# A change to a kernel

A Trainium2 kernel in raw Bass. Each change is traced through the code before it is run; then its result is given, and at the end why.

## The inputs

From the reference program:

~~~python
kernel_name = 'mk_gnn_preln_d2_gnn_r32_7ccac9'
~~~

The reference program's inputs, by name, type and shape:

~~~text
x: float32 [3125, 256]
src: int32 [50000]
dst: int32 [50000]
edge_attr_64: float32 [50000, 64]
edge_type_3: int32 [50000]
L0_gnn_W1: float32 [256, 576]
L0_gnn_b1: float32 [256]
L0_gnn_W2: float32 [256, 256]
L0_gnn_b2: float32 [256]
L0_gnn_W_ih: float32 [768, 256]
L0_gnn_b_ih: float32 [768]
L0_gnn_W_hh: float32 [768, 256]
L0_gnn_b_hh: float32 [768]
L1_gnn_Win: float32 [256, 256]
L1_gnn_b_in: float32 [256]
L1_gnn_Wq: float32 [3, 256, 256]
L1_gnn_bq: float32 [3, 256]
L1_gnn_Wk: float32 [3, 256, 256]
L1_gnn_bk: float32 [3, 256]
L1_gnn_Wv: float32 [3, 256, 256]
L1_gnn_bv: float32 [3, 256]
L1_gnn_Eemb: float32 [3, 3, 256]
L1_gnn_Wo: float32 [3, 256, 256]
L1_gnn_bo: float32 [3, 256]
L1_gnn_ln_g: float32 [3, 256]
L1_gnn_ln_b: float32 [3, 256]
L1_gnn_W1: float32 [256, 256]
L1_gnn_b1: float32 [256]
L1_gnn_W2: float32 [256, 256]
L1_gnn_b2: float32 [256]
~~~

## The kernel

This version passes the check below. Parts that the changes do not touch are left out, as marked.

~~~python
from contextlib import ExitStack
import concourse.bass as bass
from concourse import mybir
F32 = mybir.dt.float32
BF16 = mybir.dt.bfloat16
I32 = mybir.dt.int32
ALU = mybir.AluOpType
ACT = mybir.ActivationFunctionType
AX = mybir.AxisListType
P = 128
NODES, HID, EDGES, ATTR = 3125, 256, 50000, 64
HEADS, DH, LAYERS, TYPES = 4, 64, 3, 3
WIN = 16
WIN0 = 32
BLOCKS = 26
NPAD = BLOCKS * P
NWIN = NPAD // WIN
WPB = P // WIN
NWIN0, WPB0 = NWIN // 2, WPB // 2
RWIN = -(-NODES // WIN)
GT = 4
RING = 4
BODY = GT * RING
NEED = (EDGES + RWIN * (P - 1)) // P
ITERS = -(-NEED // BODY)
TILES = ITERS * BODY
TH = TILES // 2
GROUPS = TILES // GT
ROWS = TILES * P
COLS = 392
# ... lines 31 to 41 stand in the diff
PK = R_DST - R_OH
FAR = 1 << 22
NEGB = -(2.0 ** 100)
B_PREP, B_E0, B_N1 = 1, 2, 3
EPS = 1e-5
LIVE = -(-NODES // P)
PAIRS1 = -(-LIVE // 2)
OLD = 4
HTS = 4
def gnn(nc, a, out):
    ctx = ExitStack()
    with ctx:
# ... lines 54 to 61 left out
        rect = dram("edge_records", (ROWS, REC))
# ... lines 63 to 73 left out
        bigf = sb("big", [P, NWIN0 * SEG])
        big = bigf[:, 0:NWIN0 * HID].rearrange("p (v f) -> p v f", f=HID)
        work = sb("work", [P, NWIN0 * 96 + 5960])
        accr, node = work[:, 0:NWIN0 * 96], work[:, NWIN0 * 96:]
        ring = sb("ring", [P, BODY * 2 * HID])
        side = sb("side", [P, GT * HID])
        ident = sb("ident", [P, P])
        neg = sb("neg", [P, 4 * HEADS * WIN], BF16)
        wtab = sb("wtab", [P, TILES], I32)
        banks = [ctx.enter_context(nc.psum_tensor(f"bank{i}", [P, 512], F32)) for i in range(8)]
        def at(region, off, *shape, parts=P):
            n = 1
            for d in shape:
                n *= d
            v = region[0:parts, off:off + n]
            if len(shape) == 2:
                v = v.rearrange("p (a b) -> p a b", a=shape[0])
            elif len(shape) == 3:
                v = v.rearrange("p (a b c) -> p a b c", a=shape[0], b=shape[1])
            return v
# ... lines 94 to 96 left out
        def events(phase, words):
            return {w: sem(f"{phase}_{w}") for w in words.split()}
        block = ctx.enter_context(nc.Block())
        def need(eng, s, i, base, count, peeled=0):
# ... lines 101 to 103 left out
        def hold(eng):
            eng.sem_inc(entered, 1)
# ... lines 106 to 110 left out
        def pairs(eng, body):
            body(0)
            with eng.Fori(1, BLOCKS // 2) as i:
                body(i)
# ... lines 115 to 130 left out
        class Steps:
            def __init__(self, eng, s, n=0, per=0, base=0):
                self.eng, self.s, self.start, self.per, self.c = eng, s, n * per + base, per, 0
            def go(self, ins):
                ins.then_inc(self.s, 1)
                self.c += 1
            def wait(self):
                self.eng.wait_ge(self.s, self.start + self.c)
            def __call__(self, ins):
                self.go(ins)
                self.wait()
            def end(self):
                assert self.per in (0, self.c), (self.c, self.per)
                return self.c
# ... lines 145 to 148 left out
        win = accr[:, 0:392]
        loc = accr[:, 392:784]
        typ = accr[:, 784:1176]
        pen = accr[:, 1176:1568]
        dsti = accr[:, 1568:1960].bitcast(I32)
        srci = accr[:, 1960:2352].bitcast(I32)
# ... lines 155 to 179 stand in the diff
        stats1 = statistics(ring, 2048)
        stats2 = statistics(ring, 7680)
# ... lines 182 to 188 stand in the diff
        b2c = node[:, 5888:5890]
        wpq = at(node, 0, 2, 512)
        b1row = node[0:1, 1024:1536]
        xb = [node[:, 1536 + 256 * s:1792 + 256 * s] for s in range(2)]
        hb = [node[:, 2048 + 256 * s:2304 + 256 * s] for s in range(2)]
        hT = [at(node, 2560 + 256 * s, 2, P) for s in range(2)]
        hTf = [node[:, 2560 + 256 * s:2816 + 256 * s] for s in range(2)]
        qst = [node[:, 3072 + 256 * s:3328 + 256 * s] for s in range(2)]
        rec = [at(node, 512 * g, GT, REC) for g in range(RING)]
# ... lines 198 to 204 left out
        acc0 = bigf[96:128, :].rearrange("p (v f) -> p v f", f=SEG)
# ... lines 206 to 223 left out
        acc1 = work[:, 0:BLOCKS * 512].rearrange("p (b h n) -> p b h n", h=HEADS, n=P)
# ... lines 225 to 244 left out
        wo = at(ring, 0, HEADS, HID)
# ... lines 246 to 249 left out
        old = [at(ring, 1568 + 512 * s, 2, 2, P) for s in range(OLD)]
# ... lines 251 to 257 left out
        mst = [(at(ring, 7712 + 12 * s, 2, 6), at(ring, 7760 + 16 * s, 8, 2)) for s in range(OLD)]
        mwqf = node[:, E:E + 1024]
        mwq = mwqf.rearrange("p (k h m) -> p k h m", k=2, h=HEADS)
        mkv = [side[:, 512 * s:512 * (s + 1)] for s in range(2)]
        fw1, fw2 = at(node, E, 2, HID), at(node, E + 512, 2, HID)
        fb2 = ring[:, 5664:5920]
# ... lines 264 to 270 stand in the diff
        n0 = events("n0", "h hT_psum hT pq_psum pq")
        n0_x, n0_h, n0_hT, n0_q = (sems(f"n0_{w}", 2) for w in ("x", "hst", "hTst", "qst"))
        e0 = events("e0", "fold_psum fold T_psum T pre_psum pre act seg_psum added mask vstep")
        e0_rec, e0_store = (sems(f"e0_{w}", RING) for w in ("rec", "store"))
        packs = sems("packs", RING)
# ... lines 276 to 287 left out
        HALF = BLOCKS // 2
        UNITS = NWIN * HEADS - (HEADS - 1) * WPB
# ... lines 290 to 296 left out
        def stats_v(step, stats, var, root, n):
# ... lines 298 to 309 left out
            v.tensor_tensor(var_, t0, t1, ALU.add).then_inc(var, 1)
            v.wait_ge(root, n)
# ... lines 312 to 322 left out
        def stats_a(stats, var, root, n):
            nc.scalar.wait_ge(var, n)
            hold(nc.scalar)
            nc.scalar.activation(stats[1][:, 6, :], stats[1][:, 3, :], ACT.Sqrt).then_inc(root, 1)
        @block.sync
        def _(sp):
            def after(s, count):
                sp.wait_ge(s, count)
                hold(sp)
# ... lines 332 to 334 left out
            for v, w in ((srci, "src"), (dsti, "dst"), (typi, "typ")):
                sp.dma_start(v, a[w]).then_inc(pr["idx"], 16)
            sp.dma_start(xall, a["x"].rearrange("(b p) f -> p b f", p=P)).then_inc(pr["x"], 16)
            for v, w in ((wpq, "w_pq"), (b1row, "b1_row"), (w2n, "w2_n"), (b2c, "b2_c")):
                sp.dma_start(v, a[w]).then_inc(pr["weights"], 16)
            for half in range(4):
                sp.dma_start(wgate[:, half, :], a["w_gate"][:, half, :]).then_inc(pr["weights"], 16)
            def load_x_again(i):
# ... lines 343 to 366 stand in the diff
                if not isinstance(it, int):
                    after(e0["T_psum"], it * RING + (g + 1 - RING))
                    for z in range(2):
                        after(gathered[2 * g + z], it * 32)
                    after(e0["vstep"], it * RING + (g + 1 - RING))
# ... lines 372 to 374 left out
            def store_pack(it, g):
                after(e0_rec[g], it * 16 + 16)
                sp.dma_start(packd[bass.ds(it * RING + g, 1), :, :].rearrange("a p (k f) -> (a p) k f", k=GT),
                             rec[g][:, :, R_OH:R_DST]).then_inc(packs[g], 16)
# ... lines 379 to 436 left out
            def put_second(turn_, p):
                ws = slice(2 * p * WPB, (2 * p + len(live(p))) * WPB)
# ... lines 439 to 481 left out
            def output_loads(l):
                after(e1["o_psum"], l * TILES + (TILES - 2 * GT))
                for z in range(2):
                    sp.dma_start(ring[DH * z:DH * (z + 1), 0:1024], lay("w_o", l)).then_inc(layer_loads, 16)
                sp.dma_start(ring[0:DH, 1024:1040], lay("e_T", l)).then_inc(layer_loads, 16)
# ... lines 487 to 516 left out
            for p in range(PAIRS1):
                if p + OLD < PAIRS1:
                    load_old(LAYERS - 1, p + OLD)
                for b in live(p):
                    if b > 1:
                        after(fin["o"], b - 1)
                    sp.dma_start(fbase[b % 2], rows(based, b)).then_inc(f_in[b % 2], 16)
# ... lines 524 to 549 stand in the diff
                steps(pool.memset(recc[s], 0.0))
                steps(pool.memset(recc[s][:, :, R_CNT:R_CNT + 1], 1.0))
            pool.sem_inc(pr["cleared"], 1)
            all_rows = pool.to_reg(ROWS - 1)
            all_nodes = pool.to_reg(NPAD - 1)
            live_nodes = pool.to_reg(LIVE * P - 1)
# ... lines 556 to 576 stand in the diff
            def gather_rows(it):
                for g in range(RING):
                    pool.wait_ge(e0_rec[g], it * 16 + 16)
                    hold(pool)
                    for k in range(GT):
                        t = GT * g + k
                        if not isinstance(it, int) and k % 2 == 0:
                            pool.wait_ge(e0["pre"], it * (BODY // 2) + (t // 2 + 1 - BODY // 2))
                            hold(pool)
                        pool.indirect_dma_start(qg[t], None, qrows, bass.IndirectOffsetOnAxis(
                            ap=rec[g][:, k, R_DST:R_DST + 1].bitcast(I32), axis=0), bounds_check=all_nodes,
                            oob_is_err=False).then_inc(gathered[2 * g + k // 2], 16)
            bodies(pool, gather_rows)
            barrier(pool, B_E0)
            def store_x1(i):
                for s in range(2):
# ... lines 593 to 597 left out
                    pool.dma_start(cntd[:, bass.ds((i * 2 + s) * P, P)], cts[s]).then_inc(n1_out[s], 16)
            pairs(pool, store_x1)
            for s in range(2):
                pool.wait_ge(n1_out[s], 32 * HALF)
            barrier(pool, B_N1)
            def put_hidden(turn_, b):
                pool.wait_ge(mid["hT"], turn_ * LIVE + (b + 1))
# ... lines 605 to 613 left out
            for b in range(LIVE):
                pool.wait_ge(en["base"], b + 1)
                pool.dma_start(rows(based, b), ibase[b % 2]).then_inc(en_base[b % 2], 16)
                put_hidden(0, b)
                ws = slice(b * WPB, (b + 1 if b < LIVE - 1 else BLOCKS) * WPB)
# ... lines 619 to 627 left out
            def edges1(l):
                def gather_kv(it):
                    for g in range(RING):
                        pool.wait_ge(packs[g], (l * ITERS + (ITERS + it)) * 16 + 16)
                        hold(pool)
                        for k in range(GT):
# ... lines 634 to 637 left out
                            pool.indirect_dma_start(kv[t], None, kvrows, bass.IndirectOffsetOnAxis(
                                ap=index[g][:, k:k + 1].bitcast(I32), axis=0), bounds_check=live_nodes,
                                oob_is_err=False).then_inc(gathered[2 * g + k // 2], 16)
# ... lines 641 to 659 left out
        def _(act_):
# ... lines 661 to 663 left out
            def nodes0(i):
                for s in range(2):
                    b = i * 2 + s
                    act_.wait_ge(n0_x[s], i * 16 + 16)
                    need(act_, n0["hT_psum"], i, i * 2, s - 1)
                    need(act_, n0_h[s], i, 0, i * 16)
                    hold(act_)
                    sc_.activation(hb[s], xb[s], ACT.Relu, bias=stats0[1][:, 1, :][:, bass.ds(b, 1)],
                                   scale=stats0[1][:, 0, :][:, bass.ds(b, 1)]).then_inc(n0["h"], 1)
                    act_.wait_ge(n0["h"], i * 2 + (s + 1))
                    act_.dma_start(rows(h0d, b), hb[s]).then_inc(n0_h[s], 16)
                    act_.wait_ge(n0["hT_psum"], i * 2 + (s + 1))
                    need(act_, n0["pq_psum"], i, i * 2, s - 1)
                    need(act_, n0_hT[s], i, 0, i * 16)
                    hold(act_)
                    sc_.activation(hTf[s], banks[s][:, 0:256], ACT.Copy).then_inc(n0["hT"], 1)
                    act_.wait_ge(n0["hT"], i * 2 + (s + 1))
                    act_.dma_start(rows(h0Td, b), hTf[s]).then_inc(n0_hT[s], 16)
                    act_.wait_ge(n0["pq_psum"], i * 2 + (s + 1))
                    need(act_, n0_q[s], i, 0, i * 16)
                    hold(act_)
                    for w in range(WPB0):
                        sc_.activation(big[0:WIN0, bass.ds(b * WPB0 + w, 1), :].rearrange("p a n -> p (a n)"),
                                       banks[2 + s][WIN0 * w:WIN0 * (w + 1), 0:256], ACT.Copy).then_inc(n0["pq"], 1)
                    sc_.activation(qst[s], banks[2 + s][:, 256:512], ACT.Copy).then_inc(n0["pq"], 1)
                    act_.wait_ge(n0["pq"], (i * 2 + (s + 1)) * 5)
                    act_.dma_start(rows(qrows, b), qst[s]).then_inc(n0_q[s], 16)
# ... lines 691 to 701 left out
            def turned0(it, g):
                grp = it * RING + g
                act_.wait_ge(e0["T_psum"], grp + 1)
                if not (isinstance(it, int) and it == 0 and g < 2):
                    act_.wait_ge(e0["pre_psum"], (grp - 1) * 2)
                hold(act_)
                sc_.activation(lh[g % 2], banks[g % 2][0:R_CNT, :], ACT.Copy).then_inc(e0["T"], 1)
                if not (isinstance(it, int) and it == 0):
                    act_.wait_ge(e0_store[g], it * 32)
                hold(act_)
                sc_.activation(mk0[g], banks[g % 2][R_OH:R_CNT, :], ACT.Copy, scale=-1.0, bias=1.0
                               ).then_inc(e0["mask"], 1)
# ... lines 714 to 807 left out
            def root(l, p):
# ... lines 809 to 812 left out
            def norm(l, b):
# ... lines 814 to 820 left out
            def turned(l, b, last=False):
# ... lines 822 to 830 left out
                t.then_inc(mid["hT"], 1)
# ... lines 832 to 868 left out
                following(LAYERS - 1, b)
            hidden_relu(LIVE - 1)
        @block.vector
        def _(v):
# ... lines 873 to 899 stand in the diff
                    b = bass.ds(i * 2 + s, 1)
                    v.bn_stats(stats0[0][:, b, :].rearrange("p a c -> p (a c)"), xall[:, b, :].rearrange("p a f -> p (a f)")
                               ).then_inc(pr["x_read"], 1)
# ... lines 903 to 917 stand in the diff
                v.tensor_scalar(lemat[z], itile[0:NWIN // 2, :], tcol[z], None, ALU.is_ge).then_inc(pr["below"], 1)
            v.wait_ge(pr["win_psum"], 1)
            for z in range(2):
                step(v.tensor_scalar(wtab[:, z * TH:(z + 1) * TH], banks[6 + z][:, 0:TH], float(NWIN - 1), None,
                                     ALU.min))
            step(v.tensor_scalar(wtab0, wtab[0:1, :], 1, None, ALU.arith_shift_right))
# ... lines 924 to 1022 stand in the diff
                for k in range(GT):
                    if not (k == 0 and isinstance(grp, int) and grp == 0):
                        v.wait_ge(e0["added"], grp * GT + k)
                    hold(v)
                    v.tensor_tensor(acc0[:, bass.ds(ws[k], 1), :], acc0[:, bass.ds(ws[k], 1), :],
                                    sum_bank(g)[WIN0 * k:WIN0 * (k + 1), 0:SEG].unsqueeze(1), ALU.add
                                    ).then_inc(e0["added"], 1)
            def pre_add0(it, g, z):
                grp = it * RING + g
                v.wait_ge(e0["pre_psum"], grp * 2 + (z + 1))
# ... lines 1033 to 1038 left out
            def edges0(it):
                for g in range(RING):
                    pre_add0(it, g, 0)
                    early = isinstance(it, int) and it == 0 and g < 2
                    if not early:
                        ws = windows(mybir.EngineType.DVE, it * BODY + (g - 2) * GT, wtab0, NWIN0)
# ... lines 1045 to 1051 left out
                    v.tensor_copy(index0[g].unsqueeze(2).bitcast(I32), rec[g][:, :, R_DST:R_END].bitcast(I32)
                                  ).then_inc(e0["vstep"], 1)
# ... lines 1054 to 1056 left out
            for g in (RING - 2, RING - 1):
                ws = windows(mybir.EngineType.DVE, TILES + (g - RING) * GT, wtab0, NWIN0)
# ... lines 1059 to 1061 left out
            v.tensor_tensor(brz, brz, brzh, ALU.add).then_inc(n1["vstep"], 1)
            v.wait_ge(n1["vstep"], 1)
# ... lines 1064 to 1066 left out
                    st = Steps(v, n1["vstep"], b, 7, 1)
# ... lines 1068 to 1087 left out
            stats_v(Steps(v, n1["vstep"], 0, 0, 1 + 7 * BLOCKS), stats1, pr["var"], pr["root"], 2)
# ... lines 1089 to 1105 left out
            def base(b):
# ... lines 1107 to 1109 left out
                v.tensor_tensor(ibase[b % 2], ix[b % len(ix)], ih[b % 2], ALU.add).then_inc(en["base"], 1)
# ... lines 1111 to 1120 left out
            def edges1(l):
                def softmax_head(it, g):
# ... lines 1123 to 1129 left out
                    ws = None
                    if not (isinstance(it, int) and g < 2):
                        ws = windows(mybir.EngineType.DVE, it * BODY + (g - 2) * GT, wtab[32:33, :], UNITS)
# ... lines 1133 to 1178 left out
                def group(it):
                    for g in range(RING):
                        ws = softmax_head(it, g)
                        softmax_tail(it, g, ws)
                bodies(v, group)
                for g in (RING - 2, RING - 1):
                    t = TILES + (g - RING) * GT
                    ws = windows(mybir.EngineType.DVE, t, wtab[32:33, :], UNITS)
# ... lines 1187 to 1189 left out
            def variance(l, p):
                bst, st4 = mst[p % OLD]
                st, n = Steps(v, mid["vstat"], l, VSTAT, 2 * p + 12 * p), len(live(p))
                mean, var, t0, t1 = (st4[:, j, 0:n] for j in range(2, 6))
# ... lines 1194 to 1209 left out
                v.tensor_tensor(var, t0, t1, ALU.add).then_inc(mid["var"], 1)
                return st
            def scales(l, p, st):
                st4, n = mst[p % OLD][1], len(live(p))
                rstd, nmr, mean, var, t0, t1, root = (st4[:, j, 0:n] for j in range(7))
# ... lines 1215 to 1221 left out
                v.tensor_tensor(nmr, mean, rstd, ALU.mult).then_inc(mid["stat"], 1)
# ... lines 1223 to 1247 left out
            for p in range(PAIRS1):
                for b in live(p):
# ... lines 1250 to 1257 left out
                        v.wait_ge(f_out[b % 2], 16 * (b // 2))
                    sf = Steps(v, e1["vgroup"], b, 1, 3 * LAYERS * GROUPS)
                    sf(v.tensor_tensor(fo[b % 2], banks[7][:, 0:HID], fbase[b % 2], ALU.add))
                    v.tensor_tensor(fo[b % 2], fo[b % 2], fb2, ALU.add).then_inc(fin["o"], 1)
        @block.tensor
# ... lines 1263 to 1272 stand in the diff
            t.then_inc(pr["base_psum"], 1)
            pe.wait_ge(pr["below"], 2)
            for half in range(2):
                for z in range(2):
# ... lines 1277 to 1298 stand in the diff
                    for k in range(2):
                        mm(banks[2 * m + half][:, 0:n], w2n[:, k, P * m:P * (m + 1)],
                           wgate[:, k, 512 * half:512 * half + n], start=k == 0, stop=k == 1)
            for half, n in ((0, 512), (1, 256)):
                for k in range(2):
# ... lines 1304 to 1317 left out
            def pre0(it, g, ws):
                grp = it * RING + g
                pe.wait_ge(e0["T"], grp + 1)
                for z in range(2):
# ... lines 1322 to 1328 left out
                    t.then_inc(e0["pre_psum"], 1)
            def sums0(grp, g):
                pe.wait_ge(e0["act"], grp * 2 + 2)
                pe.wait_ge(e0["vstep"], grp + 1)
# ... lines 1333 to 1342 left out
            def edges0(it, more=True):
                for g in range(RING):
                    ws = windows(mybir.EngineType.PE, it * BODY + g * GT, wtab0, NWIN0)
# ... lines 1346 to 1448 left out
            def edges1(l):
# ... lines 1450 to 1490 left out
                def group(it, more=True):
                    for g in range(RING):
                        ws = windows(mybir.EngineType.PE, it * BODY + g * GT, wtab, NWIN)
# ... lines 1494 to 1507 left out
                messages(TILES - GT, GROUPS - 1, RING - 1)
            def output(l, p):
                q, n = p % OLD, len(live(p))
                pe.wait_ge(m_old[q], l * (32 * len(range(q, PAIRS1, OLD))) + 32 * (p // OLD + 1))
# ... lines 1512 to 1522 stand in the diff
                    t = mm(y, cc[q][:, P * j:P * (j + 1)], eb, start=False, stop=True)
                t.then_inc(mid["y"], 1)
            def opening(l):
                pe.wait_ge(layer_loads, (l + 1) * 96)
                pe.wait_ge(e1["added"], l * TILES + (TILES + 1))
# ... lines 1528 to 1530 left out
                mm(banks[7][0:4, 0:HID], ident[0:1, 0:4], borow, start=False, stop=True).then_inc(mid["eb_psum"], 1)
# ... lines 1532 to 1534 left out
            def turn_block(l, b):
                pe.wait_ge(mid["t"], l * LIVE + (b + 1))
                if b > 1:
                    pe.wait_ge(mid["hT"], (l + 1) * LIVE + (b - 1))
# ... lines 1539 to 1562 left out
            def first_layer(b):
                pe.wait_ge(mid["hT"], LAYERS * LIVE + (b + 1))
# ... lines 1565 to 1642 left out
~~~

## The check

Each version is built for the chip and then run in the instruction-level simulator with its race detector on. The run must end, and the outputs must be finite and agree with the reference within bounds. A version can fail by a data race, a semaphore race, a deadlock, NaN or inf, wrong values, a read of memory that it has not written, or a refusal by the build. The simulator fills memory that was never written with NaN and refuses most reads of bytes that still belong to an earlier tile.

## Change 1, to the kernel above

~~~diff
--- before.py
+++ after.py
@@ -31,11 +31,9 @@
 EPAD = P * COLS
 CH = 7
 CHUNKS = COLS // CH
-QC = 56
-NQ = COLS // QC
-WPP = 26
-PARTS = NWIN // WPP
-PAIRS = QC // (2 * CH)
+STREAMS = 4
+SCOLS = COLS // STREAMS
+TURNS = SCOLS // CH
 REC = 128
 R_OH0, R_ATTR, R_OH, R_CNT, R_DST, R_END = 0, 32, 96, 112, 116, 117
 SEG = HID + 4
@@ -155,25 +153,23 @@
         typi = accr[:, 2352:2744].bitcast(I32)
         pos = accr[:, 2744:3136]
         loc0 = accr[:, 3136:3528]
-        off, cnt, ntl, tbi, zrow = (accr[:, 3528 + NWIN * i:3528 + NWIN * (i + 1)] for i in range(5))
+        off = [accr[:, 3528 + NWIN * i:3528 + NWIN * (i + 1)] for i in range(STREAMS)]
+        ntl = accr[:, 4360:4360 + NWIN]
         toti = accr[:, 4568:4568 + NWIN].bitcast(I32)
-        PE1 = QC + 1
-        hot = at(accr, 4776, WPP, PE1)
-        hotf = accr[:, 4776:4776 + WPP * PE1]
-        run = at(accr, 6258, WPP, PE1)
-        runf = accr[:, 6258:6258 + WPP * PE1]
+        hot = [accr[:, 4776 + 728 * i:4776 + 728 * (i + 1)].bitcast(BF16).rearrange("p (c w) -> p c w", c=CH)
+               for i in range(STREAMS)]
+        chosen = [accr[:, 7688 + 104 * i:7688 + 104 * (i + 1)].bitcast(BF16) for i in range(STREAMS)]
+        upto = [accr[:, 8104 + NWIN * i:8104 + NWIN * (i + 1)] for i in range(STREAMS - 1)]
+        tbi, zrow = accr[:, 8728:8728 + NWIN], accr[:, 8936:8936 + NWIN]
+        winb, iwinb = accr[:, 2352:2548].bitcast(BF16), accr[:, 9144:9248].bitcast(BF16)
         low3 = accr[32:64, 6258:6258 + TILES].bitcast(I32)
         lemat = [accr[0:NWIN // 2, 4776 + TILES * z:4776 + TILES * (z + 1)] for z in range(2)]
-        keep = at(accr, 7740, WPP, PE1)
-        keepf = accr[:, 7740:7740 + WPP * PE1]
-        placed = accr[:, 9222:9278]
         iwin = accr[:, 9278:9278 + NWIN]
         slot = [accr[:, 9784 + 8 * s:9784 + 8 * s + CH].bitcast(I32) for s in range(2)]
         ni, na, nb = (accr[:, 9800 + 8 * i:9800 + 8 * i + CH].bitcast(I32) for i in range(3))
         tcol = [accr[0:NWIN // 2, 9824 + z:9825 + z] for z in range(2)]
         iloc = accr[:, 9832:9832 + WIN0]
         ityp = accr[:, 9864:9867]
-        prod = at(ring, BODY * HID - WPP * QC, WPP, QC)
         recc = [at(side, 0, CH, REC), at(ring, BODY * HID + 4 * 768, CH, REC)]
         xall = big[:, 0:BLOCKS, :]
         stats0 = statistics(node, 4224)
@@ -182,7 +178,8 @@
         itile = ring[:, BODY * REC:BODY * REC + TILES]
         index0 = [node[:, 5200 + GT * g:5200 + GT * (g + 1)] for g in range(RING)]
         wtab0 = node[0:1, 4608:4608 + TILES].bitcast(I32)
-        ones, before = node[:, 4096:4096 + P], node[:, 5216:5216 + P]
+        ones = node[:, 4096:4096 + P]
+        beforeb, afterb, onesb = (node[:, o:o + P // 2].bitcast(BF16) for o in (5216, 5280, 5892))
         blank = at(ring, 0, BODY, REC)
         wgate = at(ring, BODY * HID, 4, 768)
         w2n = at(node, 5376, 2, HID)
@@ -264,7 +261,7 @@
         fuT = [at(ring, 4640 + HID * s, 2, P) for s in range(2)]
         fbase = [side[:, HID * s:HID * (s + 1)] for s in range(2)]
         fo = [side[:, 512 + HID * s:512 + HID * (s + 1)] for s in range(2)]
-        pr = events("pr", "consts idx weights x x_read var root norm cnt pre_psum tile_base base_psum below win_psum "
+        pr = events("pr", "consts idx weights x x_read var root norm hot hot_free rank_psum pos tile_base base_psum below win_psum "
                           "blank cleared rec pool vstep rstep")
         gathered = sems("gathered", 2 * RING)
         pr_attr, pr_scat = sems("pr_attr", 2), sems("pr_scat", 2)
@@ -343,24 +340,25 @@
                 for s in range(2):
                     need_sp(n0["h"], i, i * 2, s - 1)
                     sp.dma_start(xb[s], rows(a["x"], i * 2 + s)).then_inc(n0_x[s], 16)
-            def load_attr(i):
-                for s in range(2):
-                    if isinstance(i, int):
+            def load_attr(m):
+                for s in range(STREAMS):
+                    z = s % 2
+                    if isinstance(m, int) and m == 0 and s < 2:
                         after(pr["cleared"], 1)
                     else:
-                        after(pr_scat[s], i * (16 * CH))
-                    sp.dma_start(recc[s][:, :, R_ATTR:R_ATTR + ATTR], a["attr"].rearrange("(p c) f -> p c f", p=P)[
-                        :, bass.ds(i * (2 * CH) + s * CH, CH), :]).then_inc(pr_attr[s], 16)
+                        after(pr_scat[z], m * (2 * 16 * CH) + s // 2 * (16 * CH))
+                    sp.dma_start(recc[z][:, :, R_ATTR:R_ATTR + ATTR], a["attr"].rearrange("(p c) f -> p c f", p=P)[
+                        :, bass.ds(m * CH + s * SCOLS, CH), :]).then_inc(pr_attr[z], 16)
             load_attr(0)
             after(pr["x_read"], BLOCKS)
             sp.dma_start(big[R_ATTR:R_ATTR + ATTR, :, :], a["w1_attr"].unsqueeze(1).broadcast_to([ATTR, NWIN0, HID])
                          ).then_inc(pr["weights"], 16)
             load_x_again(0)
-            with sp.Fori(1, HALF) as i:
-                load_attr(i)
-                load_x_again(i)
-            with sp.Fori(HALF, CHUNKS // 2) as i:
-                load_attr(i)
+            with sp.Fori(1, HALF) as m:
+                load_attr(m)
+                load_x_again(m)
+            for m in range(HALF, TURNS):
+                load_attr(m)
             after(pr["weights"], 144)
             barrier(sp, B_PREP)
             def load_records(it, g):
@@ -524,26 +522,26 @@
         @block.gpsimd
         def _(pool):
             steps = Steps(pool, pr["pool"])
-            for m in (ident, before, ones):
-                last = pool.memset(m[:, :], 1.0 if m is ones else 0.0)
-                steps(last)
+            for mat in (ident, beforeb, afterb, ones, onesb):
+                steps(pool.memset(mat[:, :], 1.0 if mat is ones or mat is onesb else 0.0))
             steps(pool.affine_select(out=ident[:, :], in_=ident[:, :], compare_op=ALU.not_equal, fill=1.0, base=0,
                                      pattern=[[-1, P]], channel_multiplier=1))
-            steps(pool.affine_select(out=before[:, :], in_=before[:, :], compare_op=ALU.is_ge, fill=1.0, base=0,
+            steps(pool.affine_select(out=beforeb[:, :], in_=beforeb[:, :], compare_op=ALU.is_ge, fill=1.0, base=0,
                                      pattern=[[-1, P]], channel_multiplier=1))
+            steps(pool.affine_select(out=afterb[:, :], in_=afterb[:, :], compare_op=ALU.is_gt, fill=1.0, base=0,
+                                     pattern=[[1, P]], channel_multiplier=-1))
+            for v, n in ((iwin, NWIN), (iloc, WIN0), (ityp, TYPES), (itile, TILES)):
+                steps(pool.iota(v, pattern=[[1, n]], base=0, channel_multiplier=0,
+                                allow_small_or_imprecise_dtypes=True))
+            steps(pool.memset(zrow, 0.0))
+            pool.sem_inc(pr["consts"], 1)
             steps(pool.memset(neg[:, :], 0.0))
             steps(pool.affine_select(out=neg[:, :].rearrange("p (c n) -> p c n", n=WIN),
                                      in_=neg[:, :].rearrange("p (c n) -> p c n", n=WIN),
                                      compare_op=ALU.not_equal, fill=NEGB, base=0, pattern=[[0, 16], [-1, WIN]],
                                      channel_multiplier=1))
-            for v, n in ((iwin, NWIN), (iloc, WIN0), (ityp, TYPES), (itile, TILES)):
-                steps(pool.iota(v, pattern=[[1, n]], base=0, channel_multiplier=0,
-                                allow_small_or_imprecise_dtypes=True))
-            for v, val in ((keepf, 1.0), (zrow, 0.0), (pos, 0.0)):
-                steps(pool.memset(v, val))
-            steps(pool.memset(keep[:, :, 0:1], 0.0))
-            pool.sem_inc(pr["consts"], 1)
             steps(pool.memset(ring[:, 8064:8192], 0.0))
+            steps(pool.memset(ring[:, BODY * REC + TILES:BODY * HID], 0.0))
             steps(pool.memset(blank[:, :, :], 0.0))
             steps(pool.memset(blank[:, :, R_DST:R_DST + 1].bitcast(I32), FAR))
             for s in range(2):
@@ -556,21 +554,21 @@
             with pool.Fori(0, ITERS) as i:
                 pool.dma_start(rect[bass.ds(i * (BODY * P), BODY * P), :].rearrange("(p k) f -> p k f", k=BODY),
                                blank).then_inc(pr["blank"], 16)
-            pool.wait_ge(pr["x_read"], BLOCKS)
-            steps(pool.memset(acc0, 0.0))
+            steps(pool.memset(bigf[96:128, BLOCKS * HID:], 0.0))
             pool.wait_ge(pr["blank"], 16 * ITERS)
-            def scatter(i):
-                for s in range(2):
-                    pool.wait_ge(pr["rec"], i * 2 + (s + 1))
-                    pool.wait_ge(pr_attr[s], i * 16 + 16)
+            def scatter(m):
+                for s in range(STREAMS):
+                    z = s % 2
+                    pool.wait_ge(pr["rec"], m * STREAMS + (s + 1))
+                    pool.wait_ge(pr_attr[z], m * 32 + (s // 2 * 16 + 16))
                     hold(pool)
                     for j in range(CH):
-                        pool.indirect_dma_start(rect, bass.IndirectOffsetOnAxis(ap=slot[s][:, j:j + 1], axis=0),
-                                                recc[s][:, j, :], None, bounds_check=all_rows, oob_is_err=False
-                                                ).then_inc(pr_scat[s], 16)
+                        pool.indirect_dma_start(rect, bass.IndirectOffsetOnAxis(ap=slot[z][:, j:j + 1], axis=0),
+                                                recc[z][:, j, :], None, bounds_check=all_rows, oob_is_err=False
+                                                ).then_inc(pr_scat[z], 16)
             scatter(0)
-            with pool.Fori(1, CHUNKS // 2) as i:
-                scatter(i)
+            with pool.Fori(1, TURNS) as m:
+                scatter(m)
             for s in range(2):
                 pool.wait_ge(pr_scat[s], 16 * CH * (CHUNKS // 2))
             barrier(pool, B_PREP)
@@ -873,27 +871,95 @@
             step = Steps(v, pr["vstep"])
             v.wait_ge(pr["idx"], 48)
             v.wait_ge(pr["consts"], 1)
-            hits = [hotf[:, 0:COLS], runf[:, 0:COLS]]
-            scratch = hits[0].bitcast(I32)
+            scratch = accr[:, 4776:4776 + COLS].bitcast(I32)
             step(v.tensor_scalar(scratch, srci, 4, None, ALU.arith_shift_right))
             step(v.tensor_copy(win, scratch))
+            step(v.tensor_copy(typ, typi))
+            step(v.tensor_copy(winb, win))
+            step(v.tensor_copy(iwinb, iwin))
             step(v.tensor_scalar(scratch, srci, WIN - 1, None, ALU.bitwise_and))
             step(v.tensor_copy(loc, scratch))
             step(v.tensor_scalar(scratch, srci, WIN0 - 1, None, ALU.bitwise_and))
             step(v.tensor_copy(loc0, scratch))
-            step(v.tensor_copy(typ, typi))
             step(v.tensor_scalar(pen, win, 0.0, float(FAR), ALU.is_lt, ALU.mult))
-            step(v.tensor_scalar(pen, pen, -1.0, None, ALU.add))
-            v.sem_inc(pr["cnt"], 2)
-            with v.Fori(0, NWIN // 2) as i:
-                for s in range(2):
-                    w = bass.ds(i * 2 + s, 1)
-                    v.wait_ge(pr["cnt"], i * 2 + (s + 1))
-                    v.tensor_scalar(hits[s], win, iwin[:, w], 0.0, ALU.is_equal, ALU.add,
-                                    accum_out=cnt[:, w]).then_inc(pr["cnt"], 1)
-            v.wait_ge(pr["cnt"], NWIN + 2)
-            hold(v)
+            def one_hots(m, s):
+                v.tensor_tensor(hot[s], winb[:, bass.ds(m * CH + s * SCOLS, CH)].unsqueeze(2)
+                                .broadcast_to([P, CH, NWIN]), iwinb.unsqueeze(1).broadcast_to([P, CH, NWIN]),
+                                ALU.is_equal).then_inc(pr["hot"], 1)
+            for s in range(STREAMS):
+                one_hots(0, s)
+            with v.Fori(1, TURNS) as m:
+                for s in range(STREAMS):
+                    v.wait_ge(pr["hot_free"], m * STREAMS + (s + 1 - STREAMS))
+                    hold(v)
+                    one_hots(m, s)
+            v.wait_ge(pr["hot_free"], TURNS * STREAMS)
+            totals = [banks[4 + s][:, 0:NWIN] for s in range(STREAMS)]
+            step(v.tensor_copy(upto[0], totals[0]))
+            step(v.tensor_tensor(upto[1], upto[0], totals[1], ALU.add))
+            step(v.tensor_tensor(upto[2], upto[1], totals[2], ALU.add))
+            step(v.tensor_tensor(ntl, upto[2], totals[3], ALU.add))
+            step(v.tensor_scalar(toti, ntl, float(P - 1), None, ALU.add))
+            step(v.tensor_scalar(toti, toti, 7, None, ALU.arith_shift_right))
+            step(v.tensor_copy(ntl, toti))
+            step(v.tensor_tensor_scan(tbi, ntl, zrow, 0.0, ALU.add, ALU.add))
+            step(v.tensor_tensor(off[0], tbi, ntl, ALU.subtract))
+            step(v.tensor_scalar(off[0], off[0], float(P), None, ALU.mult))
+            for s in range(STREAMS - 1):
+                step(v.tensor_tensor(off[s + 1], off[0], upto[s], ALU.add))
             v.sem_inc(pr["tile_base"], 1)
+            RECS = 10
+            def record(m, s):
+                z = s % 2
+                cols = bass.ds(m * CH + s * SCOLS, CH)
+                if isinstance(m, int) and m == 0 and s < 2:
+                    v.wait_ge(pr["cleared"], 1)
+                else:
+                    v.wait_ge(pr_scat[z], m * (2 * 16 * CH) + s // 2 * (16 * CH))
+                hold(v)
+                st = Steps(v, pr["rstep"], m * STREAMS + s, RECS)
+                def one_hot(first, n, l):
+                    st.go(v.tensor_tensor(recc[z][:, :, first:first + n],
+                                          l[:, cols].unsqueeze(2).broadcast_to([P, CH, n]),
+                                          iloc[:, 0:n].unsqueeze(1).broadcast_to([P, CH, n]), ALU.is_equal))
+                st.go(v.tensor_tensor(ni, pos[:, cols], pen[:, cols], ALU.add))
+                one_hot(R_OH0, WIN0, loc0)
+                st.wait()
+                st.go(v.tensor_scalar(na, ni, P - 1, 2, ALU.bitwise_and, ALU.arith_shift_left))
+                st.go(v.tensor_scalar(nb, ni, 7, GT - 1, ALU.arith_shift_right, ALU.bitwise_and))
+                one_hot(R_OH, WIN, loc)
+                st.wait()
+                st.go(v.tensor_tensor(na, na, nb, ALU.bitwise_or))
+                st.go(v.tensor_tensor(recc[z][:, :, R_CNT + 1:R_DST], typ[:, cols].unsqueeze(2)
+                                      .broadcast_to([P, CH, TYPES]),
+                                      ityp.unsqueeze(1).broadcast_to([P, CH, TYPES]), ALU.is_equal))
+                st.wait()
+                st.go(v.tensor_scalar(nb, ni, 9, 9, ALU.arith_shift_right, ALU.arith_shift_left))
+                st.go(v.tensor_copy(recc[z][:, :, R_DST:R_END].bitcast(I32), dsti[:, cols].unsqueeze(2)))
+                st.wait()
+                st.go(v.tensor_tensor(slot[z], na, nb, ALU.bitwise_or))
+                st.wait()
+                hold(v)
+                v.sem_inc(pr["rec"], 1)
+                assert st.end() == RECS
+            def turn_of_edges(m):
+                for s in range(STREAMS):
+                    v.wait_ge(pr["hot_free"], m * STREAMS + (s + 1 - STREAMS + TURNS * STREAMS))
+                    hold(v)
+                    one_hots(m, s)
+                for i in range(CH):
+                    for s in range(STREAMS):
+                        n = STREAMS * i + s
+                        v.wait_ge(pr["rank_psum"], m * (CH * STREAMS) + (n + 1))
+                        hold(v)
+                        v.scalar_tensor_tensor(chosen[s], hot[s][:, i, :], 1.0, banks[4 + s][:, 0:NWIN], ALU.mult,
+                                               ALU.mult, accum_out=pos[:, bass.ds(m * CH + (s * SCOLS + i), 1)]
+                                               ).then_inc(pr["pos"], 1)
+                v.wait_ge(pr["pos"], m * (CH * STREAMS) + CH * STREAMS)
+                hold(v)
+                for s in range(STREAMS):
+                    record(m, s)
+            turn_of_edges(0)
             v.wait_ge(pr["x"], 16)
             with v.Fori(0, BLOCKS // 2) as i:
                 for s in range(2):
@@ -903,15 +969,10 @@
             v.wait_ge(pr["x_read"], BLOCKS)
             stats_v(step, stats0, pr["var"], pr["root"], 1)
             v.sem_inc(pr["norm"], 1)
-            v.wait_ge(pr["pre_psum"], 1)
-            step(v.tensor_scalar(toti, banks[4][:, 256:256 + NWIN], float(P - 1), None, ALU.add))
-            step(v.tensor_scalar(toti, toti, 7, None, ALU.arith_shift_right))
-            step(v.tensor_copy(ntl, toti))
-            step(v.tensor_tensor_scan(tbi, ntl, zrow, 0.0, ALU.add, ALU.add))
-            v.sem_inc(pr["tile_base"], 1)
-            step(v.tensor_tensor(off, tbi, ntl, ALU.subtract))
-            step(v.tensor_scalar(off, off, float(P), None, ALU.mult))
-            step(v.tensor_tensor(off, off, banks[4][:, 0:NWIN], ALU.add))
+            step(v.memset(bigf[96:128, 0:BLOCKS * HID], 0.0))
+            with v.Fori(1, TURNS) as m:
+                turn_of_edges(m)
+            v.wait_ge(pr["hot_free"], 2 * TURNS * STREAMS)
             v.wait_ge(pr["base_psum"], 1)
             for z in range(2):
                 step(v.tensor_copy(tcol[z], banks[5][0:NWIN // 2, P * z:P * z + 1]))
@@ -924,99 +985,6 @@
             step(v.tensor_scalar(low3, wtab[32:64, :], WPB - 1, None, ALU.bitwise_and))
             step(v.tensor_scalar(wtab[32:64, :], wtab[32:64, :], 256 - WPB, 2, ALU.bitwise_and, ALU.arith_shift_left))
             step(v.tensor_tensor(wtab[32:64, :], wtab[32:64, :], low3, ALU.bitwise_or))
-            RANK = 7
-            class Rank:
-                def __init__(self, q, j, n):
-                    self.st = Steps(v, pr["vstep"], n, RANK, rank_start)
-                    self.cols, self.ws = bass.ds(q * QC, QC), bass.ds(j * WPP, WPP)
-                def offsets(self):
-                    self.st.go(v.tensor_copy(hot[:, :, 0:1], off[:, self.ws].unsqueeze(2)))
-                def compare(self):
-                    self.st.wait()
-                    self.st.go(v.tensor_tensor(
-                        hot[:, :, 1:PE1], win[:, self.cols].unsqueeze(1).broadcast_to([P, WPP, QC]),
-                        iwin[:, self.ws].unsqueeze(2).broadcast_to([P, WPP, QC]), ALU.is_equal))
-                def count(self):
-                    self.st.wait()
-                    self.st.go(v.tensor_tensor_scan(runf, keepf, hotf, 0.0, ALU.mult, ALU.add))
-                def carry(self):
-                    self.st.wait()
-                    hold(v)
-                    self.st.go(v.tensor_copy(off[:, self.ws].unsqueeze(2), run[:, :, QC:PE1]))
-                def select(self):
-                    self.st.go(v.tensor_tensor(prod, run[:, :, 1:PE1], hot[:, :, 1:PE1], ALU.mult))
-                def reduce(self):
-                    self.st.wait()
-                    self.st.go(v.tensor_reduce(placed, prod.rearrange("p w c -> p c w"), AX.X, ALU.add))
-                def place(self):
-                    self.st.wait()
-                    self.st.go(v.tensor_tensor(pos[:, self.cols], pos[:, self.cols], placed, ALU.add))
-                    self.st.wait()
-                def whole(self):
-                    self.offsets(), self.compare(), self.count(), self.carry(), self.select(), self.reduce()
-                    self.place()
-            RECS = 10
-            def record(i, s, r=None):
-                cols = bass.ds(i * (2 * CH) + s * CH, CH)
-                if isinstance(i, int):
-                    v.wait_ge(pr["cleared"], 1)
-                else:
-                    v.wait_ge(pr_scat[s], i * (16 * CH))
-                st = Steps(v, pr["rstep"], i * 2 + s, RECS)
-                def one_hot(first, n, l):
-                    st.go(v.tensor_tensor(recc[s][:, :, first:first + n],
-                                          l[:, cols].unsqueeze(2).broadcast_to([P, CH, n]),
-                                          iloc[:, 0:n].unsqueeze(1).broadcast_to([P, CH, n]), ALU.is_equal))
-                if r:
-                    r.offsets()
-                st.go(v.tensor_tensor(ni, pos[:, cols], pen[:, cols], ALU.add))
-                if r:
-                    r.compare()
-                st.wait()
-                st.go(v.tensor_scalar(na, ni, P - 1, 2, ALU.bitwise_and, ALU.arith_shift_left))
-                st.go(v.tensor_scalar(nb, ni, 7, GT - 1, ALU.arith_shift_right, ALU.bitwise_and))
-                if r:
-                    r.count()
-                st.wait()
-                st.go(v.tensor_tensor(na, na, nb, ALU.bitwise_or))
-                one_hot(R_OH0, WIN0, loc0)
-                if r:
-                    r.carry()
-                    r.select()
-                st.wait()
-                st.go(v.tensor_scalar(nb, ni, 9, 9, ALU.arith_shift_right, ALU.arith_shift_left))
-                one_hot(R_OH, WIN, loc)
-                if r:
-                    r.reduce()
-                st.wait()
-                st.go(v.tensor_tensor(slot[s], na, nb, ALU.bitwise_or))
-                st.go(v.tensor_tensor(recc[s][:, :, R_CNT + 1:R_DST], typ[:, cols].unsqueeze(2)
-                                      .broadcast_to([P, CH, TYPES]),
-                                      ityp.unsqueeze(1).broadcast_to([P, CH, TYPES]), ALU.is_equal))
-                st.go(v.tensor_copy(recc[s][:, :, R_DST:R_END].bitcast(I32), dsti[:, cols].unsqueeze(2)))
-                st.wait()
-                hold(v)
-                v.sem_inc(pr["rec"], 1)
-                if r:
-                    r.place()
-            rank_start = step.c
-            hold(v)
-            with v.Fori(0, PARTS) as j:
-                Rank(0, j, j).whole()
-            assert PARTS == 2 * PAIRS
-            def chunk_pair(q, jj):
-                for s in range(2):
-                    part = jj * 2 + s
-                    record(q * PAIRS + jj, s, Rank(q + 1, part, (q + 1) * PARTS + part))
-            chunk_pair(0, 0)
-            with v.Fori(1, PAIRS) as jj:
-                chunk_pair(0, jj)
-            with v.Fori(1, NQ - 1) as q:
-                with v.Fori(0, PAIRS) as jj:
-                    chunk_pair(q, jj)
-            with v.Fori((NQ - 1) * PAIRS, CHUNKS // 2) as i:
-                for s in range(2):
-                    record(i, s)
             barrier(v, B_PREP)
             def add0(grp, ws, g):
                 v.wait_ge(e0["seg_psum"], grp + 1)
@@ -1263,10 +1231,66 @@
         def _(pe):
             mm = nc.tensor.matmul
             pe.wait_ge(pr["consts"], 1)
+            def counts(m, first=False, last=False):
+                for s in range(STREAMS):
+                    pe.wait_ge(pr["hot"], m * STREAMS + (s + 1))
+                    hold(pe)
+                    for i in range(CH):
+                        t = mm(banks[4 + s][:, 0:NWIN], onesb, hot[s][:, i, :], start=first and i == 0,
+                               stop=last and i == CH - 1)
+                    t.then_inc(pr["hot_free"], 1)
+            counts(0, first=True)
+            with pe.Fori(1, TURNS - 1) as m:
+                counts(m)
+            counts(TURNS - 1, last=True)
             pe.wait_ge(pr["tile_base"], 1)
-            mm(banks[4][:, 0:NWIN], before[:, :], cnt, start=True, stop=True)
-            mm(banks[4][:, 256:256 + NWIN], ones[:, :], cnt, start=True, stop=True).then_inc(pr["pre_psum"], 1)
-            pe.wait_ge(pr["tile_base"], 2)
+            for s in range(STREAMS):
+                mm(banks[4 + s][:, 0:NWIN], ident[:, :], off[s], start=True, stop=True)
+            def ranks(m, pieces=None):
+                def passed(i, s):
+                    pe.wait_ge(pr["pos"], m * (CH * STREAMS) + (STREAMS * i + s + 1))
+                    hold(pe)
+                    return mm(banks[4 + s][:, 0:NWIN], afterb, hot[s][:, i, :], start=False, stop=True,
+                              skip_group_check=True)
+                for i in range(CH):
+                    for s in range(STREAMS):
+                        if i == 0:
+                            pe.wait_ge(pr["hot"], m * STREAMS + (TURNS * STREAMS + s + 1))
+                            hold(pe)
+                        else:
+                            passed(i - 1, s)
+                        mm(banks[4 + s][:, 0:NWIN], beforeb, hot[s][:, i, :], start=False, stop=True,
+                           skip_group_check=True).then_inc(pr["rank_psum"], 1)
+                    if pieces:
+                        pieces(m - 1, i)
+                for s in range(STREAMS):
+                    passed(CH - 1, s).then_inc(pr["hot_free"], 1)
+            ranks(0)
+            pe.wait_ge(pr["weights"], 144)
+            def turned0(i, s):
+                pe.wait_ge(n0["h"], i * 2 + (s + 1))
+                hold(pe)
+                for k in range(2):
+                    t = nc.tensor.transpose(banks[s][:, P * k:P * (k + 1)], hb[s][:, P * k:P * (k + 1)],
+                                            ident[:, :])
+                t.then_inc(n0["hT_psum"], 1)
+            def rows0(i, s):
+                pe.wait_ge(n0["hT"], i * 2 + (s + 1))
+                if not isinstance(i, int):
+                    pe.wait_ge(n0["pq"], (i * 2 + (s - 1)) * 5)
+                hold(pe)
+                mm(banks[2 + s][:, :], hT[s][:, 0, :], wpq[:, 0, :], start=True, stop=False)
+                mm(banks[2 + s][:, :], hT[s][:, 1, :], wpq[:, 1, :], start=False, stop=False)
+                mm(banks[2 + s][:, :], ones[0:1, :], b1row, start=False, stop=True).then_inc(n0["pq_psum"], 1)
+            def node_piece(i, at_):
+                if at_ in (0, 3):
+                    turned0(i, at_ // 3)
+                elif at_ in (2, 5):
+                    rows0(i, at_ // 3)
+            assert TURNS == HALF + 1
+            ranks(1, lambda m, at_: node_piece(0, at_))
+            with pe.Fori(2, TURNS) as m:
+                ranks(m, node_piece)
             for z in range(2):
                 t = nc.tensor.transpose(banks[5][0:NWIN // 2, P * z:P * (z + 1)],
                                         tbi[:, NWIN // 2 * z:NWIN // 2 * (z + 1)], ident[:, :])
@@ -1277,22 +1301,6 @@
                     t = mm(banks[6 + half][:, 0:TH], ones[0:NWIN // 2, :], lemat[z][:, half * TH:(half + 1) * TH],
                            start=z == 0, stop=z == 1)
             t.then_inc(pr["win_psum"], 1)
-            pe.wait_ge(pr["weights"], 144)
-            def nodes0(i):
-                for s in range(2):
-                    b = i * 2 + s
-                    pe.wait_ge(n0["h"], b + 1)
-                    for k in range(2):
-                        t = nc.tensor.transpose(banks[s][:, P * k:P * (k + 1)], hb[s][:, P * k:P * (k + 1)],
-                                                ident[:, :])
-                    t.then_inc(n0["hT_psum"], 1)
-                    pe.wait_ge(n0["hT"], b + 1)
-                    if not isinstance(i, int):
-                        pe.wait_ge(n0["pq"], (i * 2 + (s - 1)) * 5)
-                    mm(banks[2 + s][:, :], hT[s][:, 0, :], wpq[:, 0, :], start=True, stop=False)
-                    mm(banks[2 + s][:, :], hT[s][:, 1, :], wpq[:, 1, :], start=False, stop=False)
-                    mm(banks[2 + s][:, :], ones[0:1, :], b1row, start=False, stop=True).then_inc(n0["pq_psum"], 1)
-            pairs(pe, nodes0)
             barrier(pe, B_PREP)
             for m in range(2):
                 for half, n in ((0, 512), (1, 256)):
@@ -1512,11 +1520,11 @@
                 hold(pe)
                 for j, b in enumerate(live(p)):
                     y = banks[2 + p % 4][:, HID * j:HID * (j + 1)]
+                    for k in range(2):
+                        mm(y[:, P * k:P * (k + 1)], old[q][:, j, k, :], ident[:, :], start=k == 0, stop=False,
+                           is_transpose=True)
                     for h in range(HEADS):
-                        mm(y, acc1[:, b, h, :], wo[:, h, :], start=h == 0,
-                           stop=False)
-                    for k in range(2):
-                        mm(y[:, P * k:P * (k + 1)], old[q][:, j, k, :], ident[:, :], start=False, stop=False)
+                        mm(y, acc1[:, b, h, :], wo[:, h, :], start=False, stop=False)
                     if p == 0 and j == 0:
                         pe.wait_ge(mid["eb"], l + 1)
                         hold(pe)
~~~

### Trace

1. Hunks in order.
   - Constants: QC/WPP/PARTS go; STREAMS=4, SCOLS=98, TURNS=14.
   - Layout in `accr`: new `off[4]`, `hot[4]`, `chosen`, `upto`, `winb`, `iwinb`; `prod`, `run`, `keep` go. In `node`: `beforeb`, `afterb`, `onesb`.
   - Semaphores `hot hot_free rank_psum pos` replace `cnt pre_psum`.
   - SP: `load_attr` takes four streams over two record buffers.
   - Pool: constants reordered, `consts` raised earlier, `x_read` wait dropped, memset of `acc0` split, scatter over four streams.
   - DVE: one-hots, totals, offsets, ranks, records; a memset of `bigf[96:128, 0:BLOCKS*HID]`.
   - PE: `counts`, `ranks`, node pieces interleaved; banks 4-7 for ranks, 0-3 for nodes.
   - `output`: two transposes open each accumulation group.

2. Layout. NWIN=208, NWIN0=104, so `accr` has 9984 columns. `off` is 3528..4360, `ntl` ..4568, `toti` ..4776, `hot` 4776+4*728=7688 (728 words = 1456 bf16 = 7*208), `chosen` ..8104, `upto` ..8728, `tbi` ..8936, `zrow` ..9144, `iwinb` ..9248, `iwin` from 9278. No overlap. `winb` (2352:2548) lies on `typi`; `step(v.tensor_copy(typ, typi))` completes first. With TILES=592, `lemat` (4776..5960) and `low3` (6258..6850) lie on `hot`, and are written after `v.wait_ge(pr["hot_free"], 2 * TURNS * STREAMS)`. In `node`, `beforeb` 5216..5280 and `afterb` ..5344 take the old `before`; `onesb` 5892..5956 is past `b2c` (5890) and inside 5960. Lines 198-204 are left out, so other views there are unseen.

3. Is bf16 exact here? Windows reach 207, below 256, and one-hots are 0 or 1. Matmul sums land in fp32 PSUM. `off` goes through fp32 `ident` and stays under 75776. Exact.

4. Count phase. `one_hots(0,s)` raises `hot` to 4. At m=1, s=0 DVE waits `hot_free>=1`, raised by `counts(0)` after seven matmuls on `hot[0]`. At m=13, s=3 it waits 52, the increment of turn 12, s=3. PE waits `hot` 1..56. Only i=0 of turn 0 has start, one bank per stream, so bits stay set and the rest add. DVE reads totals after 56; PE rewrites banks 4-7 only after `tile_base>=1`, raised after waited steps. Those banks have one user at a time.

5. Masks. `beforeb` keeps 0 where p-j>=0, else 1: matmul gives the sum over p<j. `afterb` keeps 0 where j-p>0, else 1: the sum over p>=j. Together they make the column total. So each bank shows offset plus exclusive rank when read, and dropping the old `-1` from `pen` matches, since the old rank was inclusive. `off[s+1]=off[0]+upto[s]` starts stream s+1 after the totals of streams 0..s. Slots are unique.

6. Rank handshake. m=0: PE waits `hot>=57`, adds before, `rank_psum`=1. DVE waits 1, reads bank 4, `pos`=1. PE at i=1, s=0 waits `pos>=1`, adds after(0), then before(1), `rank_psum`=5; DVE n=4 waits 5. Last, `passed(6,3)` waits `pos>=28` and raises `hot_free` to 60. m=1, s=0: DVE waits 57, `one_hots`, `hot`=61; PE waits 61. m=13: `hot_free` ends at 112. The other streams use other banks, so a PE write never meets a DVE read of its bank. `chosen[s]` is rewritten only after the earlier instruction's `pos`, through PE.

7. Operands of `scalar_tensor_tensor`: one bf16 SBUF tensor, one fp32 PSUM tensor, immediate 1.0, output bf16 `chosen`, accumulator to fp32 `pos`. One PSUM input is within the rule of the Trainium skill's PSUM page. Could the sum take bf16-rounded products, ruining ranks above 256? The Trainium skill's VectorE page gives FP32 internal compute, and the destination of the sum is fp32; rounding belongs to the output stream. How the accumulator default is chosen is not printed. This stays as residual risk. `pos` lost its memset, but m*7+s*98+i covers all 392 columns before `record` reads them, behind `v.wait_ge(pr["pos"], ...28)`.

8. Records. Steps: ni, oh0 | na, nb, oh | na, typ | nb, dst | slot = 10 = RECS. `record(0,2)` waits `pr_scat[0]>=112`, the seven scatters of stream 0; `record(1,0)` waits 224, `record(13,2)` waits 3024. SP uses the same thresholds before refilling attributes. Pool waits `pr_attr[z]` 16, 32, then 48. The second load on z is issued only after scatters that had waited for the first, so no two share the count in flight. The final 16*7*28=3136 equals 14*2*7*16. Padding has hot zero, pos 0, slot FAR: out of bounds and dropped.

9. Deadlock? Turn 0 needs pool scatters; the pool no longer waits for `x_read`, so DVE can do turn 0 before its statistics. SP finishes `load_attr(0)` on those scatters, then `x_read`, the ninth weight DMA (144), `load_x_again(0)`. PE waits 144 after `ranks(0)`, which is all turn 0 needs. `ranks(1)` pieces use node pair 0, already loaded by SP before `load_attr(1)`. In a middle trip, `load_attr(6)` needs records of turn 6, hence `ranks(6)`, whose pieces need pair 5, loaded before. The last, m=13, uses pair 12. ACT per block alternates h, hT, pq; PE pieces at 0, 2, 3, 5 follow that order. No cycle.

10. Split memset. `xall` is columns 0..6656 of `bigf`. Pool clears 6656 onward at partitions 96..127, disjoint from the x DMA. DVE clears 0..6656 after `x_read`, all before B_PREP. w1_attr takes partitions 32..95 and ACT 0..31. Disjoint. Early `consts` follows ident, masks, iotas and `zrow`; `neg` is not touched by the other engines' printed prep code. `itile` sits at ring 2048..2640, while blank ends at 2048 and the new memset starts at 2640.

11. `output`. Transpose k=0 with start clears the bank's bits, k=1 finds them clear and overwrites its 128 columns. By the PSUM page of the Trainium skill an fp32 transpose sets its bits, so the heads add over 256 columns. j=1's start clears j=0's bits only after j=0's last matmul; data stays. fp32 in and out agree.

12. No fault found. The riskiest new access is the DVE read of banks 4-7 between two PE additions, closed by `pe.wait_ge(pr["pos"], ...)` in `passed` and by the `rank_psum` wait. Residual doubt lies with the bf16 output beside the fp32 accumulator, the group check in `output`, and unseen lines. The forecast is a pass.

Verdict before the run: it passes the check (chance of passing: 82 in 100).

### Result

The version passed the check. It also gave the right result on a Trainium2 chip.

## Why change 1 passed

A near version produced NaN or inf:

~~~text
NonfiniteError: ring has 21296 nan elements, 32.4951171875%
~~~

From that version to this one:

~~~diff
--- before.py
+++ after.py
@@ -542,4 +542,5 @@
                                      channel_multiplier=1))
             steps(pool.memset(ring[:, 8064:8192], 0.0))
+            steps(pool.memset(ring[:, BODY * REC + TILES:BODY * HID], 0.0))
             steps(pool.memset(blank[:, :, :], 0.0))
             steps(pool.memset(blank[:, :, R_DST:R_DST + 1].bitcast(I32), FAR))
~~~

The easiest thing to break was ring columns 2640 to 4096. TILES is 592, so `blank` and `itile` cover columns 0 to 2640 (BODY*REC = 2048, plus 592). Before the change, `prod = at(ring, BODY * HID - WPP * QC, WPP, QC)` began at 4096 - 1456 = 2640, and the `select` step wrote all 1456 columns. Removing the old rank pass left these bytes without a printed writer in preparation. `pool.memset(ring[:, BODY * REC + TILES:BODY * HID], 0.0)` writes exactly them.

The near version lacks only that line. Its message names `ring` and 21296 NaN elements. At 32.4951171875%, the access holds 65536 elements, which is 128 × 512. A likely reader is a pair of gathered query tiles: `gather_rows` uses `bounds_check=all_nodes, oob_is_err=False`, blank records carry index `FAR`, and a skipped row likely keeps its old bytes. If `qg` tiles are 256 columns wide from column 0, the tile at index 10 has 176 uncleared columns, and 121 × 176 = 21296, which fits 121 skipped rows there and none in the tile at index 11. The definition of `qg` is left out and the message names no instruction, so this is only a likely match.

The rule that never-written memory is filled with NaN comes from the check. The rest comes from the code.

The trace in hindsight. The forecast was right. One detail is false: step 1 lists `prod` under the layout in `accr`, but the removed line is `prod = at(ring, ...)`, so its columns were in `ring`. The pass rests on more than the trace closed: step 10 recorded that the new memset "starts at 2640" but never asked who wrote those columns before, so the deleted `prod` writes went unnoticed. Steps 4, 6, 8 and 9 recount correctly (52, 57, 3024, 144) and carry the ordering argument. The result settles the doubt in step 7 over the bf16 output beside the fp32 accumulator, and the doubt in step 12 over the group check in `output`. Steps 2 and 12 named left-out lines as unseen.

To carry over. When a change deletes a scratch buffer inside a shared region, check whether its writes also initialised bytes that a later gather with skipped out-of-bounds rows may leave untouched, and find the line that now writes them.
